# A change to a kernel

A Trainium2 kernel in raw Bass. Each change is traced through the code before it is run; then its result is given, and at the end why.

## The inputs

From the reference program:

~~~python
kernel_name = 'mk_adaln_d2_jaxref_r8_f68f57'
~~~

The reference program's inputs, by name, type and shape:

~~~text
L0_attn_hidden_states: float32 [2, 1024, 128]
L0_attn_Wq: float32 [1024, 128]
L0_attn_Wk: float32 [256, 128]
L0_attn_Wv: float32 [256, 128]
L0_attn_Wo: float32 [128, 1024]
L0_ffn_gate_w: float32 [32, 128]
L0_ffn_w1: float32 [32, 128, 96]
L0_ffn_w3: float32 [32, 128, 96]
L0_ffn_w2: float32 [32, 96, 128]
L0_ffn_e_bias: float32 [32]
L0_c: float32 [2, 128]
L0_wmod: float32 [128, 768]
L1_attn_W_q: float32 [128, 128]
L1_attn_b_q: float32 [128]
L1_attn_W_k: float32 [128, 128]
L1_attn_b_k: float32 [128]
L1_attn_W_v: float32 [128, 128]
L1_attn_b_v: float32 [128]
L1_attn_W_o: float32 [128, 128]
L1_attn_b_o: float32 [128]
L1_ffn_ln1_w: float32 [128]
L1_ffn_ln2_w: float32 [128]
L1_ffn_Wq: float32 [128, 128]
L1_ffn_bq: float32 [128]
L1_ffn_Wk: float32 [128, 32]
L1_ffn_bk: float32 [32]
L1_ffn_Wv: float32 [128, 32]
L1_ffn_bv: float32 [32]
L1_ffn_qn_w: float32 [8]
L1_ffn_kn_w: float32 [8]
L1_ffn_Wg: float32 [8, 8]
L1_ffn_bg: float32 [8]
L1_ffn_Wo: float32 [128, 128]
L1_ffn_bo: float32 [128]
L1_ffn_Wr: float32 [128, 8]
L1_ffn_br: float32 [8]
L1_ffn_W1: float32 [8, 128, 512]
L1_ffn_b1: float32 [8, 512]
L1_ffn_W2: float32 [8, 256, 128]
L1_ffn_b2: float32 [8, 128]
L1_c: float32 [2, 128]
L1_wmod: float32 [128, 768]
~~~

## The kernel

This version passes the check below. Parts that the changes do not touch are left out, as marked.

~~~python
from contextlib import ExitStack
import numpy as np
import concourse.bass as bass
from concourse import mybir
F32 = mybir.dt.float32
F32R = mybir.dt.float32r
BF16 = mybir.dt.bfloat16
U32 = mybir.dt.uint32
ALU = mybir.AluOpType
ACT = mybir.ActivationFunctionType
AX = mybir.AxisListType.X
P = 128
B, S, D = 2, 1024, 128
T = B * S
NT = T // P
NC = T // 512
TPB = S // P
CPB = S // 512
# ... lines 19 to 24 stand in the diff
def column(ap, n, inner):
    return ap.unsqueeze(2).broadcast_to((P, n, inner))
# ... lines 27 to 29 left out
        for ch in range(qt // 4 + 1):
# ... lines 31 to 35 left out
def stage_load(nc, k, a):
    with ExitStack() as c:
        sem = lambda n: c.enter_context(nc.semaphore(n))
        sb = lambda n, s, d=F32: c.enter_context(nc.sbuf_tensor(n, s, d))
        loaded, silu_done, mod_done, chain, masks_ready = (sem("ld_loaded"), sem("ld_silu"), sem("ld_mod"),
                                                           sem("ld_chain"), sem("ld_masks"))
# ... lines 42 to 48 stand in the diff
            (halves[:, :, :], a["halves"]), (cT[:, :, :], a["cT"]), (wmod[:, 0, :], a["wmod"][:, 0, :]), (k.ident[:, :], a["ident"]),
            (masks[:, :, :], a["masks"]), (wmod[:, 1, :], a["wmod"][:, 1, :]),
            (k.x[:, :, :], a["x"].rearrange("b (t p) d -> p (b t) d", p=P)), (k.wv0[:, :], a["wv0"]),
# ... lines 52 to 58 stand in the diff
            (k.wo1[:, :], a["wo1"]), (k.wr[:, :], a["wr"]), (k.b2[:, :], a["b2"]),
        ]
        k.n_params = len(later)
        with nc.Block() as block:
            @block.sync
# ... lines 64 to 69 stand in the diff
            def _(pool):
                nc.gpsimd.memset(k.y[:, :], 0.0)
            @block.scalar
            def _(act):
                act.wait_ge(loaded, 16 * len(first))
                nc.scalar.activation(sig[:, :, :], cT[:, :, :], ACT.Sigmoid).then_inc(silu_done, 1)
            @block.tensor
            def _(pe):
                pe.wait_ge(chain, 2)
                for layer in range(2):
                    for j in range(6):
                        last = nc.tensor.matmul(k.bank(layer)[:, 2 * j:2 * j + 2], wmod[:, layer, j * D:(j + 1) * D],
                                                cT[:, layer, :], start=True, stop=True)
                last.then_inc(mod_done, 1)
            @block.vector
            def _(dve):
                n = [0]
                def link(ins):
                    n[0] += 1
                    ins.then_inc(chain, 1)
                    dve.wait_ge(chain, n[0])
# ... lines 91 to 112 left out
                link(nc.vector.tensor_scalar(big, big, 0.25, None, ALU.max))
                link(nc.vector.tensor_scalar(sign, g, 0.0, 2.0, ALU.is_ge, ALU.mult))
                link(nc.vector.scalar_tensor_tensor(out=g, in0=sign, scalar=-1.0, in1=big,
# ... lines 116 to 122 stand in the diff
    k.ln_used.turns = used.turns + (NC if y is not None else 0)
    k.ln_used.tiles = used.tiles + (NT if tiles else 0)
    st, mv, std, rs, nb = k.ln_st, k.ln_mv, k.ln_std, k.ln_rs, k.ln_nb
    xn = k.tmp0
    sq = k.tmp1_flat
    width = tiles[1] if tiles else 0
    def chunk(ap, ch):
        return ap[:, ch * 512:(ch + 1) * 512]
    def four(ch):
        return slice(4 * ch, 4 * ch + 4)
    with nc.Block() as block:
        if y is None:
            @block.sync
            def _(sp):
                sp.wait_ge(k.params_ld, 16 * k.n_params)
        @block.tensor
        def _(pe):
# ... lines 140 to 146 left out
            def turn_back(ch):
                pe.wait_ge(xn_dve, used.all + ch + 1)
                pe.wait_ge(xn_act, used.all + ch + 1)
# ... lines 150 to 153 left out
            def use(ch):
                w = tiles[0]
                if y is not None and ch == 0:
# ... lines 157 to 169 stand in the diff
                for ch in range(NC):
# ... lines 171 to 178 left out
        def _(dve):
            n = [k.ln_links]
            def link(ins):
                n[0] += 1
                ins.then_inc(chain, 1)
                dve.wait_ge(chain, n[0])
# ... lines 185 to 232 left out
        def _(act):
            def deviation(ch):
                t4 = four(ch)
                act.wait_ge(spread, used.all + ch + 1)
                nc.scalar.activation(std[:, t4], mv[:, t4, 1], ACT.Sqrt, bias=k.eps[:, 0:1]).then_inc(stds, 1)
            def centre(ch):
                act.wait_ge(ready, used.all + ch + 1)
# ... lines 240 to 243 left out
            def out(ch):
                b = ch // CPB
# ... lines 246 to 258 stand in the diff
                    pre(act, ch).then_inc(scaled, 1)
# ... lines 260 to 270 left out
            out(2)
# ... lines 272 to 280 stand in the diff
    hd = 64
# ... lines 282 to 309 left out
    with ExitStack() as c:
        sem = lambda n: c.enter_context(nc.semaphore(name + n))
# ... lines 312 to 315 left out
        q_hi, v_done, m_ready = sem("q_hi"), sem("v_done"), sem("m_ready")
# ... lines 317 to 323 stand in the diff
        m_set = sem("m_set")
# ... lines 325 to 329 left out
        def score_banks(slot):
            first = 2 + 2 * (slot % 2)
# ... lines 332 to 338 left out
        block = c.enter_context(nc.Block())
# ... lines 340 to 562 left out
        def _(sp):
            def load(group):
                kv, par = divmod(group, B)
                if group >= 2:
                    sp.wait_ge(q_hi, NPROJ * (group - 1))
                sp.dma_start(k.wqk[:, par, :], wqk[kv]).then_inc(in_ld[par], 16)
# ... lines 569 to 572 left out
            def rows(group, last):
                row = k.qB[group % 2][hd:hd + 1, :, :].bitcast(F32).rearrange("o h q -> o (h q)")
# ... lines 575 to 584 left out
            def spread(g):
                sp.wait_ge(rec_done, g)
                sp.wait_ge(on_done, REP * g)
# ... lines 588 to 599 stand in the diff
                    spread(g)
                if g + 1 < G:
                    copy_q(g + 1)
                    rows(g + 1, base(g) + NPREP - 1)
                if g:
                    sp.wait_ge(w_free, base(g) + (LAST_FIN + 3 if g + 1 < G else NFIN - 1 + 3))
# ... lines 606 to 612 left out
def stage_attention8(nc, k, name, q_dram, k_dram, o_dram, oT):
    G = NKV * B
    hd = D // NH
    scale = float(hd) ** -0.5
    TERMS = 4 * hd
    CT = P // REP
    UNITS = [(0, kt) for kt in range(4)] + [(1, kt) for kt in range(TPB)]
    NU = len(UNITS)
# ... lines 621 to 659 left out
        last = NU * (G - 1) + 1
# ... lines 661 to 664 left out
    with ExitStack() as c:
        sem = lambda n: c.enter_context(nc.semaphore(name + n))
        s_full, p_done, masked, pv_done = sem("s_full"), sem("p_done"), sem("masked"), sem("pv_done")
        x_full, x_free, folded, turned = sem("x_full"), sem("x_free"), sem("folded"), sem("turned")
        o_copied = sem("o_copied")
        in_ld = [sem("in_ld0"), sem("in_ld1"), sem("in_ld2")]
# ... lines 671 to 676 left out
        Q = [k.qA[0][:, 0:2, :], k.qA[0][:, 2:4, :], k.qA[1][:, 0:2, :]]
# ... lines 678 to 687 left out
        with nc.Block() as block:
# ... lines 689 to 835 left out
            def _(pool):
                nc.gpsimd.memset(k.qA[1][:, :, :].bitcast(F32), 0.0).then_inc(cleared, 1)
                pool.wait_ge(cleared, 1)
                for at in (TERMS, 64 + TERMS):
                    ins = nc.gpsimd.memset(kOne[2][at:at + 1, :].bitcast(F32), 1.0)
                ins.then_inc(cleared, 1)
                for n in range(STEPS):
                    if on_diagonal(n):
                        lo = unit_lo(n)
                        pool.wait_ge(p_done, first_score[n + 1])
                        tile = probs(n)[:, :, lo:lo + P]
                        nc.gpsimd.affine_select(tile, tile, [[0, REP], [1, P]], ALU.is_ge, 0.0, base=0,
                                                channel_multiplier=-1).then_inc(masked, 1)
            @block.sync
            def _(sp):
# ... lines 851 to 909 left out
                sp.wait_ge(o_st, 16 * REP * (G - 1))
                sp.dma_start(oT[:, 0:S], o_dram[:, :, 0:S].rearrange("h d q -> (h d) q")).then_inc(oT_ld, 16)
                gather_sums(G - 1)
                spread(G - 1)
                store(G - 1)
# ... lines 915 to 991 stand in the diff
        ld_up = [sem("ldu0"), sem("ldu1")]
        ld_dn = [sem("ldd0"), sem("ldd1")]
# ... lines 994 to 1000 stand in the diff
        prepared = sem("prepared")
        wUp = sb("wUp", [P, 2, 2 * MT * M])
# ... lines 1003 to 1010 stand in the diff
        wH = [wf[:, par * UP:(par + 1) * UP] for par in range(2)]
        wL = [wf[:, (2 + par) * UP:(3 + par) * UP] for par in range(2)]
        dH = [k.kH[par][0:M, 0:MT * D] for par in range(2)]
        dL = [k.kH[par][0:M, S // 2:S // 2 + MT * D] for par in range(2)]
# ... lines 1015 to 1018 left out
        def acc(ch):
            return k.bank(4 + ch)
# ... lines 1021 to 1028 left out
        with nc.Block() as block:
            @block.sync
            def _(sp):
                def one(x, e):
                    return x[bass.ds(e, 1)].rearrange("o p n -> (o p) n")
# ... lines 1034 to 1036 left out
                def load_down(e, par):
                    sp.dma_start(wD[0:M, par, :], one(wd, e)).then_inc(ld_dn[par], 16)
                def load(e, par):
                    for q in range(parts):
                        sp.dma_start(k.cb[q * M // parts:(q + 1) * M // parts, par, :],
                                     comb_dram[bass.ds(parts * e + q, 1), :].broadcast_to((M // parts, T)))\
                            .then_inc(ld[par], 16)
                    if bias is not None:
                        sp.dma_start(bi[:, par, :], one(bias, e)).then_inc(ld[par], 16)
# ... lines 1046 to 1052 stand in the diff
                        sp.wait_ge(w_low, 2 * (2 * j + par - 1))
                        load_up(2 * j + par, par)
                        load_down(2 * j + par, par)
                        sp.wait_ge(f_full, JOBS * (2 * j + par - 1))
                        load(2 * j + par, par)
            @block.tensor
            def _(pe):
                def up(e, par, i):
# ... lines 1061 to 1066 stand in the diff
                        at = half_ab * MT * M + m * M
                        for r, (w, h) in enumerate(((wH, hH), (wH, hL), (wL, hH))):
                            ins = nc.tensor.matmul(bank[0:M, :], w[par][:, at:at + M], h[:, cols],
                                                   start=(r == 0), stop=(r == 2))
                    ins.then_inc(up_full, 1)
                def down(e, par, i):
                    ch, m = divmod(i, MT)
                    if i == 0:
                        pe.wait_ge(w_low, 2 * e + 2)
# ... lines 1076 to 1078 left out
                    for r, (w, f) in enumerate(((dH, fH), (dH, fL), (dL, fH))):
                        ins = nc.tensor.matmul(acc(ch), w[par][:, m * D:(m + 1) * D], f[0:M, i % 2, :],
# ... lines 1081 to 1093 stand in the diff
                            up(e, par, i + 2)
                        elif not last:
# ... lines 1096 to 1103 left out
            def _(act):
                def split(e, par, half):
                    act.wait_ge(ld_up[par], 32 * (half + 1))
                    nc.scalar.copy(wH[par], wUp[:, par, :]).then_inc(w_high, 1)
                def split_down(e, par, half):
                    act.wait_ge(ld_dn[par], 16 * (half + 1))
                    nc.scalar.copy(dH[par], wD[0:M, par, :]).then_inc(w_high, 1)
                def high(n, i):
# ... lines 1112 to 1129 stand in the diff
                        ga, gb = up_banks(i)
                        if bias is None:
                            ins = nc.scalar.activation(k.gate[0:M, i % 2, :], ga[0:M, :], ACTF)
                        else:
                            ins = nc.scalar.activation(k.gate[0:M, i % 2, :], gb[0:M, :], ACTF,
                                                       bias=bi[0:M, par, MT + m:MT + m + 1])
# ... lines 1136 to 1140 left out
                if b2 is None:
                    for ch in range(NC):
                        act.wait_ge(a_free, 2 + JOBS * (E - 1) + MT * (ch + 1))
                        finish(act, ch, acc(ch))
            @block.gpsimd
# ... lines 1146 to 1160 stand in the diff
                dve.sem_inc(a_free, 2)
                def low(n, i):
# ... lines 1163 to 1175 stand in the diff
                        dve.wait_ge(s_full, n + 1)
                        ga, gb = up_banks(i)
                        gate = k.gate[0:M, i % 2, :]
                        mul = k.gmul[0:M, i % 2, :]
                        if bias is None:
                            nc.vector.tensor_tensor(mul, gb[0:M, :], gate, ALU.mult).then_inc(up_free, 1)
                        else:
                            nc.vector.scalar_tensor_tensor(out=mul, in0=ga[0:M, :], scalar=bi[0:M, par, m:m + 1],
                                                           in1=gate, op0=ALU.add, op1=ALU.mult).then_inc(up_free, 1)
# ... lines 1185 to 1192 stand in the diff
                    dve.wait_ge(prepared, NC)
                    for ch in range(NC):
                        dve.wait_ge(a_free, 2 + JOBS * (E - 1) + MT * (ch + 1))
                        finish(dve, ch, acc(ch))
def stage_linear(nc, k, hT, y):
    with ExitStack() as c:
        sem = lambda n: c.enter_context(nc.semaphore("lin" + n))
        sb = lambda n, s, d=F32: c.enter_context(nc.sbuf_tensor("lin" + n, s, d))
        ones, proj, taken, decayed, kv_full, kv_ready, q_turned, qT_ready = (
            sem(n) for n in ("ones", "proj", "taken", "decayed", "kv_full", "kv_ready", "q_turned", "qT_ready"))
        out_full, den_done, o_copied, rec_done, o_ready, o_turned, oT_ready, y_full = (
            sem(n) for n in ("out_full", "den_done", "o_copied", "rec_done", "o_ready", "o_turned", "oT_ready",
                             "y_full"))
# ... lines 1206 to 1297 left out
def stage_rope(nc, k, qkv, q_dram, k_dram):
    HQK = NH + NKV
    hd = D // NH
    with ExitStack() as c:
        sem = lambda n: c.enter_context(nc.semaphore("rope" + n))
        sb = lambda n, s, d=F32: c.enter_context(nc.sbuf_tensor("rope" + n, s, d))
        chain, rotated, sq_ready, var_ready, std_ready, ready, turned, high, low, stored, padded = (
            sem(n) for n in ("chain", "rotated", "sq", "var", "std", "ready", "turned", "high", "low", "stored", "padded"))
        r = k.rope_out
        sq = k.rope_sq
        ms = sb("ms", [P, 3, NT * HQK])
        tiles = lambda b: slice(b * TPB, (b + 1) * TPB)
# ... lines 1310 to 1316 left out
                def link(ins):
                    n[0] += 1
                    ins.then_inc(chain, 1)
                    dve.wait_ge(chain, n[0])
# ... lines 1321 to 1371 left out
            def _(pe):
                for t in range(NT):
                    if t % TPB == 0:
                        pe.wait_ge(ready, t // TPB + 1)
                    cols = slice((t % 4) * P, (t % 4 + 1) * P)
                    nc.tensor.transpose(k.bank(t // 4)[:, cols], r[:, t, 0:D], k.ident[:, :])
                    ins = nc.tensor.transpose(k.bank(4 + t // 4)[0:32, cols], r[:, t, D:D + 32], k.ident[:, :])
                    if t % 4 == 3:
                        ins.then_inc(turned, 1)
            @block.gpsimd
            def _(pool):
                nc.gpsimd.memset(k.VP[:, :, :, hd:hd + 1], 1.0)
                nc.gpsimd.memset(k.VP[:, :, :, hd + 1:], 0.0).then_inc(padded, 1)
                pool.wait_ge(padded, 1)
                nc.gpsimd.memset(k.qA[0][:, :, :].bitcast(F32), 0.0)
                for stack in (k.kL[0], k.kL[1], k.kH[0], k.kH[1]):
                    ins = nc.gpsimd.memset(stack[:, :].bitcast(F32), 0.0)
                ins.then_inc(padded, 1)
                pool.wait_ge(padded, 2)
                for at in (4 * hd, 64 + 4 * hd):
                    for p in range(2):
                        nc.gpsimd.memset(k.kH[p][at:at + 1, :].bitcast(F32), 1.0)
            @block.sync
            def _(sp):
                for b in range(B):
                    sp.wait_ge(low, 2 * CPB * (b + 1))
                    for part in range(2):
                        cols = slice(part * T + b * S, part * T + (b + 1) * S)
                        for copy in range(2):
                            at = (2 * part + copy) * hd
                            sp.dma_start(k_dram[:, at:at + hd, b * S:(b + 1) * S],
                                         kh[:, cols].bitcast(F32)).then_inc(stored, 16)
                            at = (2 * copy + part) * hd
                            sp.dma_start(q_dram[:, at:at + hd, b * S:(b + 1) * S],
                                         qh[:, cols].bitcast(F32)).then_inc(stored, 16)
                sp.wait_ge(stored, 16 * 8 * B)
def stage_gate(nc, k, hT, oT, h2T, ln, w, bias, logits):
    g = sq = k.tmp1_flat
    E = logits.shape[2]
    with ExitStack() as c:
        sem = lambda n: c.enter_context(nc.semaphore("gate" + n))
        gate_full, gated, prod, out_full, updated = (sem(n) for n in ("full", "gated", "prod", "out", "updated"))
        sums_full, diag_ready, r_full, chain = (sem(n) for n in ("sums", "diag", "rows", "chain"))
        squared, r_std, r_ready = k.ln_sems[13:16]
        def chunk(ap, ch):
            return ap[:, ch * 512:(ch + 1) * 512]
        def by_tile(ch):
            return k.bank(ch)[:, 0:64].rearrange("p (t n) -> p t n", t=4)
        with nc.Block() as block:
# ... lines 1421 to 1455 left out
            def _(act):
                for ch in range(NC):
                    act.wait_ge(gate_full, ch + 1)
                    nc.scalar.activation(chunk(g, ch), k.bank(ch), ACT.Sigmoid, bias=k.col("bg")).then_inc(gated, 1)
                for ch in range(NC):
                    act.wait_ge(updated, ch + 1)
                    nc.scalar.activation(chunk(sq, ch), chunk(hT, ch), ACT.Square).then_inc(squared, 1)
                    act.wait_ge(sums_full, ch + 1)
                    nc.scalar.activation(k.rms_std[:, 4 * ch:4 * ch + 4], by_tile(ch)[:, :, E], ACT.Sqrt,
                                         bias=k.eps[:, 1:2], scale=1.0 / D).then_inc(r_std, 1)
            @block.vector
            def _(dve):
                n = [0]
                def link(ins):
                    n[0] += 1
                    ins.then_inc(chain, 1)
                    dve.wait_ge(chain, n[0])
# ... lines 1473 to 1506 left out
                scale_chunk(2)
# ... lines 1508 to 1514 stand in the diff
            @block.tensor
            def _(pe):
                for t in range(NT):
                    ins = nc.tensor.transpose(k.bank(t // 4)[:, (t % 4) * P:(t % 4 + 1) * P],
                                              y[:, t * P:(t + 1) * P], k.ident[:, :])
                    if t % 4 == 3:
                        ins.then_inc(turned, 1)
            @block.vector
            def _(dve):
                for ch in range(NC):
                    dve.wait_ge(turned, used.turns + ch + 1)
                    t4 = slice(4 * ch, 4 * ch + 4)
                    nc.vector.tensor_tensor(k.x[:, t4, :], k.bank(ch).rearrange("p (t d) -> p t d", t=4),
                                            k.x[:, t4, :], ALU.add).then_inc(added, 1)
            @block.sync
            def _(sp):
                for ch in range(NC):
# ... lines 1532 to 1538 stand in the diff
    k = Core()
    with ExitStack() as c:
        sb = lambda n, s, d=F32: c.enter_context(nc.sbuf_tensor(n, s, d))
        k.ps = c.enter_context(nc.psum_tensor("ps", [P, 8 * 512], F32))
        k.bank = lambda i: k.ps[:, i * 512:(i + 1) * 512]
        k.x = sb("x_res", [P, NT, D])
        k.hT = sb("hT", [P, T])
        k.y = sb("y", [P, T])
        k.cT = k.y
# ... lines 1548 to 1553 left out
        k.rB = sb("rB", [P, REP * S])
# ... lines 1555 to 1562 left out
        k.cb = shared[:, 0:4 * S].rearrange("p (s q) -> p s q", s=2)
        k.gate = PTf[:, 0:S].rearrange("p (s q) -> p s q", s=2)
        k.gmul = PTf[:, S:2 * S].rearrange("p (s q) -> p s q", s=2)
        k.hid = shared[:, 6 * S:7 * S].rearrange("p (s q) -> p s q", s=2)
# ... lines 1567 to 1569 left out
        k.oU_flat = oUf[:, 0:T]
# ... lines 1571 to 1577 left out
        k.wqk = sb("wqk", [P, 2, 3 * P])
# ... lines 1579 to 1584 left out
        k.ident = sb("ident", [P, P])
        k.ident_bf = sb("ident_bf", [P, P], BF16)
        k.masks = sb("masks", [P, 2, P], BF16)
        k.halves = sb("halves", [P, 2, 2, P], BF16)
# ... lines 1589 to 1595 stand in the diff
        k.rows = sb("rows", [P, sum(n for _, n in ROWS)])
        k.one_col = sb("one_col", [P, 1])
        k.ones = sb("ones", [P, P])
# ... lines 1599 to 1606 stand in the diff
        k.lin_wo = sb("lin_wo", [P, D])
# ... lines 1608 to 1611 left out
        k.b2 = sb("b2", [8, D])
        k.logits = sb("logits", [P, NT, 32])
        starts = {}
        at = 0
# ... lines 1616 to 1618 left out
        k.row = lambda nme: k.rows[:, starts[nme][0]:starts[nme][0] + starts[nme][1]]
        k.col = lambda nme: k.cols[:, COLS.index(nme):COLS.index(nme) + 1]
        k.mod_col = lambda layer, j, b: k.mod[:, layer, j, b:b + 1]
        dram = lambda n, s: nc.dram_tensor(n, s, F32, kind="Internal").ap()
        comb0, comb1 = dram("comb0", (96, T)), dram("comb1", (8, T))
        q_dram, k_dram = dram("q_split", (NH, 32, T)), dram("k_split", (NKV, 32, T))
# ... lines 1625 to 1634 stand in the diff
        def store_v(dve, t, bank):
# ... lines 1636 to 1641 left out
        def store_logits(E, bias):
            def store(dve, t, bank):
                o = k.logits[:, t, 0:E]
                if bias is None:
                    return nc.vector.tensor_copy(o, bank)
# ... lines 1647 to 1656 stand in the diff
            return nc.vector.scalar_tensor_tensor(out=ffn_qkv[:, t, :], in0=bank, scalar=k.rms_r[:, t:t + 1],
                                                  in1=k.row("ffn_b"), op0=ALU.mult, op1=ALU.add)
        stage_ln(nc, k, "n3", k.hT, m1(4), m1(3), k.y, None, (k.ffn_w[:, :], 192, store_qkv), rms=k.col("ln1"))
        stage_rope(nc, k, ffn_qkv, q_dram, k_dram)
# ... lines 1661 to 1667 stand in the diff
        def finish1(dve, ch, acc):
# ... lines 1669 to 1675 stand in the diff
    i = np.arange(P)
    hd = D // NH
    masks = np.zeros((P, 2, P), f)
# ... lines 1679 to 1682 left out
    for part in range(2):
        rows = slice(part * 64, (part + 1) * 64)
        halves[:, 0, part, :] = np.tile(np.eye(P, dtype=f)[rows], (2, 1))
        halves[:, 1, part, :] = np.tile(masks[rows, 1, :], (2, 1))
    dec = np.exp(-pos / f(S)).astype(f).reshape(TPB, P).T
    inv = (1.0 / f(10000.0) ** (np.arange(0, hd, 2, dtype=f) / f(hd))).astype(f)
# ... lines 1689 to 1697 stand in the diff
def packed(w):
    return w.transpose(1, 0, 2).reshape(D, 24, P).transpose(1, 0, 2)
def layout(inp):
    g = {n: np.asarray(v) for n, v in inp.items()}
    t = lambda n: g[n].T
    cols = {"lin_bo": g["L1_attn_b_o"], "bg": np.tile(g["L1_ffn_bg"], NH), "ffn_bo": g["L1_ffn_bo"],
            "ln1": g["L1_ffn_ln1_w"], "ln2": g["L1_ffn_ln2_w"],
            "q_w": np.tile(g["L1_ffn_qn_w"], NH), "k_w": np.tile(g["L1_ffn_kn_w"], NH)}
    rows = {"e_bias": g["L0_ffn_e_bias"],
# ... lines 1707 to 1711 left out
    wqk = np.concatenate([wk, wk, wq], axis=2).transpose(1, 0, 2)
# ... lines 1713 to 1745 left out
~~~

## The check

Each version is built for the chip and then run in the instruction-level simulator with its race detector on. The run must end, and the outputs must be finite and agree with the reference within bounds. A version can fail by a data race, a semaphore race, a deadlock, NaN or inf, wrong values, a read of memory that it has not written, or a refusal by the build. The simulator fills memory that was never written with NaN and refuses most reads of bytes that still belong to an earlier tile. The race detector takes semaphore waits and drains, with what follows from them, as order. Queue order serves between TensorE's matmuls and transposes, except in the row-tile case below; on another engine it does not order a compute instruction's write after an earlier compute instruction's read, whatever the distance. It also counts as data races, when nothing orders them, two engines on one PSUM bank and 32-partition quadrant, reads included; two matmuls from different row tiles of one tiling mode into one bank and quadrant; and two Pool instructions in which different Q7 cores both read or both write the same 16 partitions, the cores being counted from each operand's start partition. A wait on an engine's compute instruction covers its earlier compute instructions. Most reads of SBUF or PSUM bytes last written under another tensor's name are refused, padding included.

## Change 1, to the kernel above

~~~diff
--- before.py
+++ after.py
@@ -19,6 +19,8 @@
 NH, NKV = 16, 4
 REP = NH // NKV
 MASKED = -1e30
+ABSENT = -3e38
+CHOSEN = 3e38
 LN_EPS, RMS_EPS = 1e-5, 1e-6
 class Core:
     pass
@@ -42,7 +44,7 @@
         cT = sb("cT", [P, 2, B])
         sig = sb("cT_sig", [P, 2, B])
         wmod = sb("wmod", [P, 2, 6 * D])
-        masks = sb("masks_f32", [P, 2, P])
+        masks = k.rB[:, 4 * P:6 * P].rearrange("p (a n) -> p a n", a=2)
         halves = k.rB[:, 0:4 * P].rearrange("p (a n) -> p a n", a=4)
         tmp = sb("mod_tmp", [P, 3, 8])
         first = [
@@ -52,7 +54,7 @@
         ]
         later = [
             (k.dec[:, :], a["dec"]), (k.rope[:, :, :, :], a["rope"]),
-            (k.iota[:, :], a["iota"]), (k.headmask[:, :], a["headmask"]), (k.headsel[:, :], a["headsel"]),
+            (k.sel[:, :, :], a["sel"]), (k.headmask[:, :], a["headmask"]), (k.headsel[:, :], a["headsel"]),
             (k.cols[:, :], a["cols"]), (k.rows[:, :], a["rows"].broadcast_to((P, k.rows.shape[1]))),
             (k.gate0[:, :], a["gate0"]), (k.lin_w[:, :], a["lin_w"]),
             (k.lin_wo[:, :], a["lin_wo"]), (k.ffn_w[:, :], a["ffn_w"]), (k.wg[:, :], a["wg"]),
@@ -64,6 +66,8 @@
             def _(sp):
                 for dst, src in first:
                     sp.dma_start(dst, src).then_inc(loaded, 16)
+                for group in range(2):
+                    sp.dma_start(k.wqk[:, group, :], a["wqk0"][0]).then_inc(k.a0_in[group], 16)
                 for dst, src in later:
                     sp.dma_start(dst, src).then_inc(k.params_ld, 16)
             @block.gpsimd
@@ -116,7 +120,7 @@
                                                     op0=ALU.add, op1=ALU.mult))
 def stage_ln(nc, k, name, dst, scale, shift, y=None, pre=None, tiles=None, rms=None):
     (chain, scaled, turned, added, spread, stds, ready, xn_dve, xn_act, back, out_full, tile_full, tile_taken,
-     squared, r_std, r_ready) = k.ln_sems
+     squared, r_std, r_ready, summed) = k.ln_sems
     used = k.ln_used
     k.ln_used = Core()
     k.ln_used.all = used.all + NC
@@ -157,13 +161,13 @@
                     pe.wait_ge(added, used.turns + NC)
                 pe.wait_ge(out_full, used.all + ch + 1)
                 if rms:
-                    pe.wait_ge(squared, ch + 1)
+                    for t in range(4 * ch, 4 * ch + 4):
+                        ins = nc.tensor.transpose(k.bank(4 + ch)[:, (t % 4) * P:(t % 4 + 1) * P],
+                                                  dst[:, t * P:(t + 1) * P], k.ident[:, :])
+                    ins.then_inc(squared, 1)
                 for t in range(4 * ch, 4 * ch + 4):
                     if ch:
                         pe.wait_ge(tile_taken, used.tiles + t - 3)
-                    if rms:
-                        nc.tensor.matmul(k.bank(t % 4)[:, width:width + 1], sq[:, t * P:(t + 1) * P],
-                                         k.one_col[:, :], start=True, stop=True)
                     nc.tensor.matmul(k.bank(t % 4)[:, 0:width], dst[:, t * P:(t + 1) * P], w,
                                      start=True, stop=True, skip_group_check=True).then_inc(tile_full, 1)
             if y is not None:
@@ -246,13 +250,14 @@
                 act.wait_ge(back, used.all + ch + 1)
                 nc.scalar.activation(chunk(dst, ch), k.bank(4 + ch), ACT.Identity, bias=shift(b),
                                      scale=scale(b)).then_inc(out_full, 1)
-                if rms:
-                    act.wait_ge(out_full, used.all + ch + 1)
-                    nc.scalar.activation(chunk(sq, ch), chunk(dst, ch), ACT.Square).then_inc(squared, 1)
             def rms_deviation(ch):
-                act.wait_ge(tile_full, used.tiles + 4 * ch + 4)
-                sums = k.ps[:, 0:4 * 512].rearrange("p (t n) -> p t n", t=4)[:, :, width]
-                nc.scalar.activation(k.rms_std[:, four(ch)], sums, ACT.Sqrt, bias=k.eps[:, 1:2],
+                act.wait_ge(squared, ch + 1)
+                for t in range(4 * ch, 4 * ch + 4):
+                    ins = nc.scalar.activation(sq[:, t * P:(t + 1) * P], k.bank(4 + ch)[:, (t % 4) * P:(t % 4 + 1) * P],
+                                               ACT.Square, accum_out=k.rms_sum[:, t:t + 1])
+                ins.then_inc(summed, 1)
+                act.wait_ge(summed, ch + 1)
+                nc.scalar.activation(k.rms_std[:, four(ch)], k.rms_sum[:, four(ch)], ACT.Sqrt, bias=k.eps[:, 1:2],
                                      scale=1.0 / D).then_inc(r_std, 1)
             if pre:
                 for ch in range(NC):
@@ -272,9 +277,10 @@
             if rms:
                 rms_deviation(1)
             centre(3)
+            if rms:
+                rms_deviation(2)
             out(3)
             if rms:
-                rms_deviation(2)
                 rms_deviation(3)
 def stage_attention64(nc, k, name, hT, wqk, wo, y):
     G = NKV * B
@@ -317,7 +323,7 @@
         qb_ld = [sem("qb_ld0"), sem("qb_ld1")]
         masked = sem("masked")
         m_row = [sem("m_row0"), sem("m_row1")]
-        in_ld = [sem("in_ld0"), sem("in_ld1")]
+        in_ld = k.a0_in
         wo_ld, sum_ld, rec_done, rec_st, rec_ld = (sem(n) for n in (
             "wo_ld", "sum_ld", "rec_done", "rec_st", "rec_ld"))
         on_done = sem("on_done")
@@ -588,12 +594,11 @@
                 sp.dma_start(rec_dram.rearrange("o (p j) -> (o p) j", p=P), k.rs[:, :]).then_inc(rec_st, 16)
                 sp.wait_ge(rec_st, 16 * g)
                 sp.dma_start(k.rB[0:hd, :], rec_dram.broadcast_to((hd, REP * S))).then_inc(rec_ld, 16)
-            load(0)
             copy_q(0)
             rows(0, NPREP - 1)
             load_wo(0)
             for g in range(G):
-                if g + 1 < G:
+                if 0 < g < G - 1:
                     load(g + 1)
                 if g:
                     gather_sums(g)
@@ -915,77 +920,7 @@
                 sp.wait_ge(o_st, 16 * REP * G)
                 sp.dma_start(oT[:, S:T], o_dram[:, :, S:T].rearrange("h d q -> (h d) q")).then_inc(oT_ld, 16)
                 sp.wait_ge(oT_ld, 32)
-def stage_combine(nc, k, name, E, logits, comb_dram, gated, e_bias):
-    with ExitStack() as c:
-        sem = lambda n: c.enter_context(nc.semaphore(name + n))
-        sb = lambda n, s, d=F32: c.enter_context(nc.sbuf_tensor(name + n, s, d))
-        chain, scored, weights, turned, copied, stored = (
-            sem(n) for n in ("chain", "scored", "weights", "turned", "copied", "stored"))
-        score = sb("score", [P, NT, E])
-        comb = sb("comb", [P, NT, E])
-        copies = comb_dram.shape[0] // E
-        pick = sb("pick", [P, NT, E])
-        top = sb("top", [P, NT, 8])
-        at = sb("at", [P, NT, 8], U32)
-        atf = sb("atf", [P, NT, 8])
-        tot = sb("tot", [P, 2, NT])
-        K = 4 if gated else 1
-        with nc.Block() as block:
-            if gated:
-                @block.scalar
-                def _(act):
-                    nc.scalar.activation(score[:, :, :], logits[:, :, :], ACT.Sigmoid).then_inc(scored, 1)
-            @block.vector
-            def _(dve):
-                n = [0]
-                def link(ins):
-                    n[0] += 1
-                    ins.then_inc(chain, 1)
-                    dve.wait_ge(chain, n[0])
-                ranked = logits
-                if gated:
-                    dve.wait_ge(scored, 1)
-                    bias = e_bias.unsqueeze(1).broadcast_to((P, NT, E))
-                    link(nc.vector.tensor_tensor(logits[:, :, :], score[:, :, :], bias, ALU.add))
-                for t in range(NT):
-                    ins = nc.vector.max(top[:, t, :], ranked[:, t, :])
-                link(ins)
-                for t in range(NT):
-                    ins = nc.vector.max_index(at[:, t, :], top[:, t, :], ranked[:, t, :])
-                link(ins)
-                link(nc.vector.tensor_copy(atf[:, :, :], at[:, :, :]))
-                iota = k.iota[:, 0:E].unsqueeze(1).broadcast_to((P, NT, E))
-                for r in range(K):
-                    o = comb if r == 0 else pick
-                    link(nc.vector.tensor_tensor(o[:, :, :], iota, atf[:, :, r:r + 1].broadcast_to((P, NT, E)),
-                                                 ALU.is_equal))
-                    if r:
-                        link(nc.vector.tensor_tensor(comb[:, :, :], comb[:, :, :], pick[:, :, :], ALU.add))
-                if gated:
-                    link(nc.vector.tensor_tensor(comb[:, :, :], comb[:, :, :], score[:, :, :], ALU.mult))
-                    link(nc.vector.tensor_reduce(tot[:, 0, :], comb[:, :, :], AX, ALU.add))
-                    link(nc.vector.reciprocal(tot[:, 1, :], tot[:, 0, :]))
-                    link(nc.vector.tensor_tensor(comb[:, :, :], comb[:, :, :], column(tot[:, 1, :], NT, E), ALU.mult))
-                nc.vector.tensor_copy(pick[:, 0, :], comb[:, 0, :]).then_inc(weights, 1)
-                for ch in range(NC):
-                    dve.wait_ge(turned, ch + 1)
-                    nc.vector.tensor_copy(k.cT[0:E, ch * 512:(ch + 1) * 512], k.bank(ch)[0:E, :]).then_inc(copied, 1)
-            @block.tensor
-            def _(pe):
-                pe.wait_ge(weights, 1)
-                for t in range(NT):
-                    ins = nc.tensor.transpose(k.bank(t // 4)[0:E, (t % 4) * P:(t % 4 + 1) * P], comb[:, t, :],
-                                              k.ident[:, :])
-                    if t % 4 == 3:
-                        ins.then_inc(turned, 1)
-            @block.sync
-            def _(sp):
-                sp.wait_ge(copied, NC)
-                rows = comb_dram.rearrange("(e r) t -> e r t", r=copies)
-                for r in range(copies):
-                    sp.dma_start(rows[:, r, :], k.cT[0:E, :]).then_inc(stored, 16)
-                sp.wait_ge(stored, 16 * copies)
-def stage_experts(nc, k, name, E, M, MT, hT, wa, wb, wd, bias, comb_dram, b2, finish, prepare=None):
+def stage_experts(nc, k, name, E, M, MT, hT, wa, wb, wd, bias, comb_dram, b2, finish, choose, prepare=None):
     with ExitStack() as c:
         sem = lambda n: c.enter_context(nc.semaphore(name + n))
         sb = lambda n, s, d=F32: c.enter_context(nc.sbuf_tensor(name + n, s, d))
@@ -994,7 +929,6 @@
         ld = [sem("ld0"), sem("ld1")]
         h_high, h_low = sem("h_high"), sem("h_low")
         w_high, w_low = sem("w_high"), sem("w_low")
-        passed = sem("passed")
         f_full, f_high = sem("f_full"), sem("f_high")
         up_full, up_free = sem("up_full"), sem("up_free")
         s_full, a_full, a_free = sem("s_full"), sem("a_full"), sem("a_free")
@@ -1003,8 +937,15 @@
         wD = sb("wD", [P, 2, MT * D])
         bi = sb("bias", [P, 2, 2 * MT])
         JOBS = NC * MT
-        parts = comb_dram.shape[0] // E
+        parts = 4 if choose.gated else 1
         NLD = 16 * (parts + (bias is not None))
+        CE, logits = choose.E, choose.logits
+        scored, weights, turned, copied, stored, rows_full, rows_taken, links = (
+            sem(n) for n in ("scored", "weights", "turned", "copied", "stored", "rows_full", "rows_taken", "links"))
+        score, comb = (k.oU_flat[:, i * NT * CE:(i + 1) * NT * CE].rearrange("p (t e) -> p t e", t=NT)
+                       for i in range(2))
+        top = sb("top", [P, NT, 8])
+        tot = sb("tot", [P, 2, NT])
         UP = 2 * MT * M
         hH, hL = (k.qA[0][:, 2 * i:2 * i + 2, :].rearrange("p s q -> p (s q)") for i in range(2))
         wf = k.qA[1][:, :, :].rearrange("p s q -> p (s q)")
@@ -1046,7 +987,14 @@
                 for e in range(2):
                     load_up(e, e)
                     load_down(e, e)
-                load(0, 0)
+                if bias is not None:
+                    sp.dma_start(bi[:, 0, :], one(bias, 0)).then_inc(ld[0], 16)
+                sp.wait_ge(copied, NC)
+                copies = comb_dram.shape[0] // CE
+                rows = comb_dram.rearrange("(e r) t -> e r t", r=copies)
+                for r in range(copies):
+                    sp.dma_start(rows[:, r, :], k.cT[0:CE, :]).then_inc(stored, 16)
+                sp.wait_ge(stored, 16 * copies)
                 load(1, 1)
                 with sp.Fori(1, E // 2) as j:
                     for par in range(2):
@@ -1061,6 +1009,8 @@
                     ch, m = divmod(i, MT)
                     if i == 0:
                         pe.wait_ge(w_low, 2 * e + 1)
+                    if isinstance(e, int) and e == 0 and m == 0:
+                        pe.wait_ge(h_low, ch + 1)
                     pe.wait_ge(up_free, JOBS * e + i + 1)
                     cols = slice(ch * 512, (ch + 1) * 512)
                     for half_ab, bank in enumerate(up_banks(i)):
@@ -1081,13 +1031,24 @@
                                                start=(opens and r == 0), stop=(closing and r == 2),
                                                skip_group_check=True)
                     ins.then_inc(a_free, 1)
+                up(0, 0, 0)
+                pe.wait_ge(weights, 1)
+                for t in range(NT):
+                    ins = nc.tensor.transpose(acc(t // 4)[0:CE, (t % 4) * P:(t % 4 + 1) * P], comb[:, t, :],
+                                              k.ident[:, :])
+                    if t % 4 == 3:
+                        ins.then_inc(turned, 1)
+                for ch in range(NC):
+                    if ch == 1:
+                        up(0, 0, 1)
+                    pe.wait_ge(copied, ch + 1)
+                    nc.tensor.matmul(acc(ch), k.sel[0:CE, choose.sel, :], k.cT[0:CE, ch * 512:(ch + 1) * 512],
+                                     start=True, stop=True, skip_group_check=True).then_inc(rows_full, 1)
                 if b2 is not None:
                     for ch in range(NC):
+                        pe.wait_ge(rows_taken, ch + 1)
                         nc.tensor.matmul(acc(ch), b2[:, :], k.cT[0:E, ch * 512:(ch + 1) * 512],
                                          start=True, stop=False, skip_group_check=True)
-                pe.wait_ge(h_low, NC)
-                up(0, 0, 0)
-                up(0, 0, 1)
                 def expert(e, par, half, first=False, last=False):
                     for i in range(JOBS):
                         if i + 2 < JOBS:
@@ -1112,18 +1073,25 @@
                     act.wait_ge(f_full, n + 1)
                     act.wait_ge(a_free, n + 1)
                     nc.scalar.copy(fH[0:M, i % 2, :], k.hid[0:M, i % 2, :]).then_inc(f_high, 1)
-                split(0, 0, 0)
-                split_down(0, 0, 0)
                 for ch in range(NC):
                     cols = slice(ch * 512, (ch + 1) * 512)
                     nc.scalar.copy(hH[:, cols], hT[:, cols]).then_inc(h_high, 1)
+                    if ch == 0 and choose.gated:
+                        nc.scalar.activation(score[:, :, :], logits[:, :, :], ACT.Sigmoid).then_inc(scored, 1)
+                    if ch == 0:
+                        split(0, 0, 0)
+                        split_down(0, 0, 0)
+                if MT > 1:
+                    for ch in range(NC):
+                        act.wait_ge(rows_full, ch + 1)
+                        nc.scalar.copy(k.cb[:, 0, ch * 512:(ch + 1) * 512], acc(ch)).then_inc(rows_taken, 1)
                 def expert(e, par, half, first=False, last=False):
                     if bias is not None:
-                        act.wait_ge(ld[par], NLD * (half + 1))
+                        act.wait_ge(ld[par], NLD * (half + 1) if par else NLD * half + 16)
                     for i in range(JOBS):
                         m = i % MT
                         act.wait_ge(up_full, JOBS * e + i + 1)
-                        if i == 1 and not last:
+                        if i == 0 and not last:
                             split(e + 1, 1 - par, half + par)
                         if i == 3 and not last:
                             split_down(e + 1, 1 - par, half + par)
@@ -1146,15 +1114,12 @@
             def _(pool):
                 def low(n, out, whole, high):
                     pool.wait_ge(w_high, n + 1)
-                    pool.sem_inc(passed, 1)
                     nc.gpsimd.tensor_tensor(out, whole, high.bitcast(F32), ALU.subtract).then_inc(w_low, 1)
+                low(0, wL[0], wUp[:, 0, :], wH[0])
+                low(1, dL[0], wD[0:M, 0, :], dH[0])
                 if b2 is not None:
                     for ch in range(NC):
                         prepare(pool, ch).then_inc(prepared, 1)
-                with pool.Fori(0, E // 2) as j:
-                    for par in range(2):
-                        low(4 * j + 2 * par, wL[par], wUp[:, par, :], wH[par])
-                        low(4 * j + 2 * par + 1, dL[par], wD[0:M, par, :], dH[par])
             @block.vector
             def _(dve):
                 dve.sem_inc(up_free, 2)
@@ -1163,13 +1128,51 @@
                     dve.wait_ge(f_high, n + 1)
                     nc.vector.tensor_tensor(fL[0:M, i % 2, :], k.hid[0:M, i % 2, :], fH[0:M, i % 2, :].bitcast(F32),
                                             ALU.subtract).then_inc(a_full, 1)
-                for ch in range(NC):
+                def low_part(ch):
                     cols = slice(ch * 512, (ch + 1) * 512)
                     dve.wait_ge(h_high, ch + 1)
                     nc.vector.tensor_tensor(hL[:, cols], hT[:, cols], hH[:, cols].bitcast(F32), ALU.subtract)\
                         .then_inc(h_low, 1)
+                n_links = [0]
+                def link(ins):
+                    n_links[0] += 1
+                    ins.then_inc(links, 1)
+                    dve.wait_ge(links, n_links[0])
+                def low_weights(n, out, whole, high):
+                    dve.wait_ge(w_high, n + 1)
+                    nc.vector.tensor_tensor(out, whole, high.bitcast(F32), ALU.subtract).then_inc(w_low, 1)
+                low_part(0)
+                if choose.gated:
+                    dve.wait_ge(scored, 1)
+                    link(nc.vector.tensor_tensor(logits[:, :, :], score[:, :, :],
+                                                 choose.e_bias.unsqueeze(1).broadcast_to((P, NT, CE)), ALU.add))
+                for t in range(NT):
+                    ins = nc.vector.max(top[:, t, :], logits[:, t, :])
+                link(ins)
+                link(nc.vector.memset(top[:, :, choose.K:8], ABSENT))
+                for t in range(NT):
+                    ins = nc.vector.match_replace(comb[:, t, :], top[:, t, :], logits[:, t, :], CHOSEN)
+                link(ins)
+                if choose.gated:
+                    link(nc.vector.scalar_tensor_tensor(out=comb[:, :, :], in0=comb[:, :, :], scalar=CHOSEN,
+                                                        in1=score[:, :, :], op0=ALU.is_equal, op1=ALU.mult))
+                    link(nc.vector.tensor_reduce(tot[:, 0, :], comb[:, :, :], AX, ALU.add))
+                    link(nc.vector.reciprocal(tot[:, 1, :], tot[:, 0, :]))
+                    nc.vector.tensor_tensor(comb[:, :, :], comb[:, :, :], column(tot[:, 1, :], NT, CE), ALU.mult)\
+                        .then_inc(weights, 1)
+                else:
+                    nc.vector.tensor_scalar(comb[:, :, :], comb[:, :, :], CHOSEN, None, ALU.is_equal)\
+                        .then_inc(weights, 1)
+                for ch in range(NC):
+                    if ch + 1 < NC:
+                        low_part(ch + 1)
+                    dve.wait_ge(turned, ch + 1)
+                    nc.vector.tensor_copy(k.cT[0:CE, ch * 512:(ch + 1) * 512], acc(ch)[0:CE, :]).then_inc(copied, 1)
                 def expert(e, par, half, first=False, last=False):
-                    dve.wait_ge(ld[par], NLD * (half + 1))
+                    if not first:
+                        dve.wait_ge(ld[par], NLD * (half + 1) if par else NLD * half + 16 * (bias is not None))
+                    elif bias is not None:
+                        dve.wait_ge(ld[0], 16)
                     for i in range(JOBS):
                         ch, m = divmod(i, MT)
                         n = JOBS * e + i
@@ -1185,8 +1188,19 @@
                         if i or not first:
                             low(n - 1, i + 1)
                         dve.wait_ge(up_free, n + 3)
-                        nc.vector.tensor_tensor(k.hid[0:M, i % 2, :], mul, k.cb[0:M, par, ch * 512:(ch + 1) * 512],
-                                                ALU.mult).then_inc(f_full, 1)
+                        rows = k.cb[0:M, par, ch * 512:(ch + 1) * 512]
+                        if first and MT == 1:
+                            dve.wait_ge(rows_full, ch + 1)
+                            rows = acc(ch)
+                        elif first and m == 0:
+                            dve.wait_ge(rows_taken, ch + 1)
+                        nc.vector.tensor_tensor(k.hid[0:M, i % 2, :], mul, rows, ALU.mult).then_inc(f_full, 1)
+                        if i == 0 and first:
+                            dve.wait_ge(w_low, 2)
+                        if i == 0 and not last:
+                            low_weights(2 * e + 2, wL[1 - par], wUp[:, 1 - par, :], wH[1 - par])
+                        if i == 3 and not last:
+                            low_weights(2 * e + 3, dL[1 - par], wD[0:M, 1 - par, :], dH[1 - par])
                 pairs(dve, expert)
                 low(JOBS * E - 1, 1)
                 if b2 is not None:
@@ -1508,7 +1522,7 @@
                 scale_chunk(3)
 def stage_finish(nc, k, y, out):
     with ExitStack() as c:
-        stored = c.enter_context(nc.semaphore("fin_stored"))
+        stored = k.params_ld
         turned, added, used = k.ln_sems[2], k.ln_sems[3], k.ln_used
         rows = out.rearrange("b (t p) d -> p (b t) d", p=P)
         with nc.Block() as block:
@@ -1532,7 +1546,7 @@
                     t4 = slice(4 * ch, 4 * ch + 4)
                     sp.wait_ge(added, used.turns + ch + 1)
                     sp.dma_start(rows[:, t4, :], k.x[:, t4, :]).then_inc(stored, 16)
-                sp.wait_ge(stored, 16 * NC)
+                sp.wait_ge(stored, 16 * (k.n_params + NC))
 COLS = ["lin_bo", "bg", "ffn_bo", "ln1", "ln2", "q_w", "k_w"]
 ROWS = [("e_bias", 32), ("lin_b", 3 * D), ("ffn_b", 192), ("br", 8)]
 def program(nc, a, out):
@@ -1589,7 +1603,7 @@
         k.mod = sb("mod", [P, 2, 6, B])
         k.dec = sb("dec", [P, TPB])
         k.rope = sb("rope", [P, 2, TPB, 4])
-        k.iota = sb("iota", [P, 32])
+        k.sel = sb("sel", [32, 2, P])
         k.headmask = sb("headmask", [P, D])
         k.headsel = sb("headsel", [P, NH])
         k.cols = sb("cols", [P, len(COLS)])
@@ -1599,8 +1613,8 @@
         k.eps = sb("eps", [P, 2])
         k.ln_st = sb("ln_st", [P, NT, 6])
         k.ln_mv = sb("ln_mv", [P, NT, 2])
-        k.ln_std, k.ln_rs, k.ln_nb, k.rms_std, k.rms_r = (
-            sb(n, [P, NT]) for n in ("ln_std", "ln_rs", "ln_nb", "rms_std", "rms_r"))
+        k.ln_std, k.ln_rs, k.ln_nb, k.rms_std, k.rms_r, k.rms_sum = (
+            sb(n, [P, NT]) for n in ("ln_std", "ln_rs", "ln_nb", "rms_std", "rms_r", "rms_sum"))
         k.wv0 = sb("wv0", [P, 256])
         k.gate0 = sb("gate0", [P, 32])
         k.lin_w = sb("lin_w", [P, 3 * D])
@@ -1625,10 +1639,11 @@
         o_dram = dram("o_heads", (NH, 8, T))
         k.ln_sems = [c.enter_context(nc.semaphore("ln_" + n)) for n in (
             "chain", "scaled", "turned", "added", "spread", "stds", "ready", "xn_dve", "xn_act", "back", "out",
-            "tile_full", "tile_taken", "squared", "r_std", "r_ready")]
+            "tile_full", "tile_taken", "squared", "r_std", "r_ready", "summed")]
         k.ln_used = Core()
         k.ln_used.all = k.ln_used.turns = k.ln_used.tiles = k.ln_links = 0
         k.params_ld = c.enter_context(nc.semaphore("params_ld"))
+        k.a0_in = [c.enter_context(nc.semaphore("a0in_ld" + n)) for n in "01"]
         stage_load(nc, k, a)
         m0 = lambda j: (lambda b: k.mod_col(0, j, b))
         m1 = lambda j: (lambda b: k.mod_col(1, j, b))
@@ -1647,10 +1662,14 @@
                 return nc.vector.tensor_tensor(o, bank, bias, ALU.add)
             return store
         stage_ln(nc, k, "n1", k.hT, m0(4), m0(3), k.y, scale_y, (k.gate0[:, :], 32, store_logits(32, None)))
-        stage_combine(nc, k, "c0", 32, k.logits, comb0, True, k.row("e_bias"))
+        choose0, choose1 = Core(), Core()
+        choose0.E, choose0.K, choose0.gated, choose0.sel = 32, 4, True, 0
+        choose0.logits, choose0.e_bias = k.logits, k.row("e_bias")
+        choose1.E, choose1.K, choose1.gated, choose1.sel = 8, 1, False, 1
+        choose1.logits = k.logits[:, :, 0:8]
         def finish0(act, ch, acc):
             nc.scalar.activation(k.y[:, ch * 512:(ch + 1) * 512], acc, ACT.Identity, scale=k.mod_col(0, 5, ch // CPB))
-        stage_experts(nc, k, "e0", 24, P, 1, k.hT, a["w1"], a["w3"], a["w2"], None, comb0, None, finish0)
+        stage_experts(nc, k, "e0", 24, P, 1, k.hT, a["w1"], a["w3"], a["w2"], None, comb0, None, finish0, choose0)
         stage_ln(nc, k, "n2", k.hT, m1(1), m1(0), k.y)
         stage_linear(nc, k, k.hT, k.y)
         def store_qkv(dve, t, bank):
@@ -1661,7 +1680,6 @@
         stage_attention8(nc, k, "a1", q_dram, k_dram, o_dram, k.tmp0_flat)
         h2T = k.rB_flat
         stage_gate(nc, k, k.hT, k.tmp0_flat, h2T, k.col("ln2"), k.wr[:, :], k.row("br"), k.logits[:, :, 0:8])
-        stage_combine(nc, k, "c1", 8, k.logits[:, :, 0:8], comb1, False, None)
         def prepare1(pool, ch):
             hc = k.hT[:, ch * 512:(ch + 1) * 512]
             return nc.gpsimd.tensor_scalar(hc, hc, k.mod_col(1, 5, ch // CPB), None, ALU.mult)
@@ -1669,7 +1687,7 @@
             cols = slice(ch * 512, (ch + 1) * 512)
             nc.vector.scalar_tensor_tensor(out=k.y[:, cols], in0=acc, scalar=k.mod_col(1, 5, ch // CPB),
                                            in1=k.hT[:, cols], op0=ALU.mult, op1=ALU.add)
-        stage_experts(nc, k, "e1", 8, P, 2, h2T, a["W1a"], a["W1b"], a["W2"], a["b1"], comb1, k.b2, finish1, prepare1)
+        stage_experts(nc, k, "e1", 8, P, 2, h2T, a["W1a"], a["W1b"], a["W2"], a["b1"], comb1, k.b2, finish1, choose1, prepare1)
         stage_finish(nc, k, k.y, out)
 def constants():
     f = np.float32
@@ -1689,9 +1707,12 @@
     ang = (pos[:, None] * inv[None, :]).astype(f)
     rope = np.stack([np.cos(ang), np.sin(ang)]).astype(f).reshape(2, TPB, P, hd // 2).transpose(2, 0, 1, 3)
     head = i // hd
+    sel = np.zeros((32, 2, P), f)
+    sel[i // 96, 0, i] = 1.0
+    sel[0, 1, :] = 1.0
     return {
         "ident": np.eye(P, dtype=f), "masks": masks, "halves": halves.reshape(P, 4, P), "dec": dec, "rope": rope,
-        "iota": np.tile(np.arange(32, dtype=f), (P, 1)),
+        "sel": sel,
         "headmask": (head[:, None] == head[None, :]).astype(f),
         "headsel": (head[:, None] == np.arange(NH)[None, :]).astype(f),
     }
~~~

### Trace

1. Inventory, in diff order.
- Constants `ABSENT`, `CHOSEN`.
- `stage_load`: `masks` becomes `k.rB[:, 4P:6P]`; `iota` gives way to `sel`; two early DMAs fill `k.wqk` on `k.a0_in`.
- `stage_ln`, rms path: PE transposes into bank 4+ch; ACT squares with `accum_out` into `rms_sum`; new `summed`; `rms_deviation(2)` moves before `out(3)`.
- Attention64: `in_ld = k.a0_in`, first two loads dropped.
- `stage_combine` is removed and folded into `stage_experts`: `score` and `comb` in `oU_flat`, `top`, `tot`, transposes and row matmuls in banks 4..7, eight semaphores, `passed` dropped, weight low parts moved from Pool to DVE.
- `stage_finish` counts on `params_ld`.
- Allocations, `choose0`/`choose1`, and the `sel` constant.

2. `masks`: halves take columns 0..511 of `rB`, masks 512..767 of 4096, so they are disjoint. The DMA counts in `first` as before. Later users of `rB` are in later blocks.

3. `k.wqk`: groups 0 and 1 both have kv = 0 (divmod by B = 2), so `a["wqk0"][0]` is right for both slots if `wqk` is `a["wqk0"]`; that call is left out. Each `a0_in` gets 16, as `load(0)` and `load(1)` gave. The loop now loads group 2 at g=1 and group G-1 at g=G-2; nothing is skipped or doubled.

4. The rms path. Can PE overwrite bank 4+ch while ACT reads it in `out`? PE waits `out_full` ch+1, incremented by that very read. It then increments `squared`, and ACT waits ch+1 before reading the bank. The four accumulators land in `rms_sum[:, t]`; `summed` on the last covers the earlier ones, and `act.wait_ge(summed, ch + 1)` closes the read. Each `rms_sum` column is written before it is read. `sq` now has no reader. `squared` still ends the stage at 4, and `k.ln_sems[13:16]` still names the same three semaphores, `summed` being appended as index 16.

5. Does moving `rms_deviation(2)` before `out(3)` lock? It needs `squared` 3, which PE gives at the start of `use(2)`, after `out_full` 3 from `out(2)`. `use(1)` before it needs tiles 0..3 taken, which needs deviation 0, already issued. If PE places `turn_back(3)` first, it needs `centre(3)`, also earlier on ACT. No cycle in either order. The old ACT wait on `tile_full` is gone. The DVE store's own wait is in left-out lines; nothing printed shows it relying on ACT.

6. The selector. Layer 0 has 24 blocks of 128 over 32 experts of 96, with `copies` = 3. Block 0 used DRAM rows 0..3, hence experts 0,0,0,1 in 32-partition parts: partitions 0..95 take expert 0, 96..127 expert 1. `sel[i // 96, 0, i]` gives exactly that. Layer 1 takes expert 0 on all partitions through `sel[0, 1, :]`. Sizes: `sel[0:32]` or `sel[0:8]` against `cT[0:CE]`, output [128, 512], one bank.

7. Top-k. `max` gives eight values; places K..7 become -3e38 after a link; `match_replace` marks the K matches with 3e38 after another link. With gating, `is_equal` times score, sum, reciprocal and product form the weights, the first three linked and the product incrementing `weights`. Without gating, `is_equal` gives 1. Both sides of the comparison are the same fp32 constant, and finite.

8. Startup order. ACT: hH chunk 0, sigmoid, splits, chunks 1..3. DVE: `low_part(0)`, routing, `weights`. PE: `up(0,0,0)` needs `w_low` 1 (Pool, after `w_high` 1), `h_low` 1 and `up_free` 1. PE then transposes all tiles. For ch=0 it waits `copied` 1; before ch=1, `up(0,0,1)` needs at most `h_low` 2, which DVE issues before its wait on `turned` 1. DVE never waits on `rows_full` before all four copies. SP waits `copied` 4. No cycle. If `pairs` passes integer 0 for the first expert, later `up` calls wait `h_low` 3 and 4; its body is left out.

9. Could banks 4..7 collide? The DVE copy out of `acc(ch)` ends in `copied` ch+1 before PE's row matmul there. For MT=1, DVE reads `acc(ch)` after `rows_full` ch+1; `down(0, ch)` consumes the f value derived from that read, through `f_full`, `f_high` and `a_full`. For MT=2, ACT copies `acc(ch)` to `cb[:, 0]`, and `b2` waits `rows_taken` ch+1. Each handover is ordered. The Trainium skill allows VectorE one PSUM tensor input; `mul` is SBUF and `rows` the only PSUM input.

10. `ld` counts. Layer 0: NLD = 64; `ld[0]` gets nothing for expert 0, so expert 2 waits 64·1+0. Layer 1: NLD = 32; 16 from the bias, then expert 2 waits 48. Par 1 waits NLD·(half+1), matching `load(1,1)`. The DRAM rows are stored and waited for before that load. Reloading `cb[0]` waits `f_full` JOBS, after every expert 0 read.

11. Two engines now increment `w_low`: a semaphore race? Pool gives 1 and 2; DVE waits `w_low` 2 before its first increment, so values 3 onward are DVE's in order. Closed by `if i == 0 and first: dve.wait_ge(w_low, 2)`.

12. `split` moved to i == 0. It overwrites `wH[1-par]`, last read by `up` of expert e-1. ACT has waited `up_full` JOBS·e+1, and the Trainium skill says matmuls complete in program order. DVE's `wL` write follows via `w_high`. At i == 3, `up_full` JOBS·e+4 puts all downs of e-1 behind. PE's `up(e+1, 0)` needs `w_low` 2e+3, from DVE at i == 0; with JOBS = 4, PE issues it at i == 2. SP's reload of `wUp` for expert 2 waits `w_low` 2, then 4 for expert 3. No lock.

13. `score` and `comb` take 1024 of the 2048 columns of `oU_flat`. Both are written before they are read. Whether fH or fL share those bytes is in left-out lines; their first writes come after `turned` and `copied`, so after the PE reads of `comb`. Finish: `params_ld` stands at 16·n_params, then 16·NC are added and the sum is waited for.

14. Space: `sel` and `rms_sum` add about 1 KiB per partition, `top` and `tot` about 0.6 KiB; no total can be formed. The riskiest access is the DVE read of `acc(ch)` as rows for expert 0, closed by `rows_full` ch+1 before it and the `a_full` chain after. No traced step yields a fault, so the forecast is a pass, with the remaining doubt in the left-out lines.

Verdict before the run: it passes the check (chance of passing: 77 in 100).

### Result

The version passed the check. It also gave the right result on a Trainium2 chip.

## Why change 1 passed

A near version failed with a data race:

~~~text
RaceCondition: Single-core race (core 0)
READ(kH0) without proper synchronization with prior op WRITE(kH0) which is Pool instruction #275, but this READ is only synchronized with Pool instructions through #274.
Prior Instruction I-5397 :  PL TensorTensor wait:S[e0w_high]>=2 out=[dt.float32r@kH0_set+512:[[1024, 128], [1, 128]]] in=[dt.float32@e0wD_set:[[256, 128], [1, 128]], dt.float32@kH0_set:[[1024, 128], [1, 128]]] op=AluOpType.subtract  update:S[e0w_low]++1
[cut]
~~~

From that version to this one:

~~~diff
--- before.py
+++ after.py
@@ -1196,4 +1196,6 @@
                             dve.wait_ge(rows_taken, ch + 1)
                         nc.vector.tensor_tensor(k.hid[0:M, i % 2, :], mul, rows, ALU.mult).then_inc(f_full, 1)
+                        if i == 0 and first:
+                            dve.wait_ge(w_low, 2)
                         if i == 0 and not last:
                             low_weights(2 * e + 2, wL[1 - par], wUp[:, 1 - par, :], wH[1 - par])
~~~

The easiest place to break was `w_low`. The change moves the weight low parts after the first two from Pool to DVE, so two engines now raise one semaphore. Pool gives 1 with `low(0, wL[0], ...)` and 2 with `low(1, dL[0], ...)`. Then DVE must give 3 with `low_weights(2 * e + 2, ...)`. PE's `down` waits `w_low` at `2 * e + 2`, which is 2 for expert 0, and takes that as proof that `dL[0]` is written.

`dve.wait_ge(w_low, 2)` makes DVE hold its first increment until both Pool increments are in. The near version lacks only this line. There DVE's wait on `w_high` at 3 says nothing of Pool's second subtract, which only needs `w_high` 2. One Pool increment plus one DVE increment can then make 2.

The message fits: the unprotected write is I-5397, Pool #275, the subtract into `kH0_set+512` that updates `e0w_low`, and the read is covered only through #274. The printed part does not name the reader; likely it is PE's `down` matmul on `dL[0]`. Before the change Pool made every increment in order. The rule, from the code and the message: a count proves a particular write only if no other increment can stand in for it.

The trace in hindsight. Step 11 decided it: it asks whether two engines on `w_low` race and closes that with the line the near version lacks. It did not name the reader at stake, `down` on `dL[0]`. Step 14 called the `acc(ch)` read the riskiest; the near run shows that the `w_low` handover also fails once its line is gone. Recounted: 64 and 48 for expert 2's `ld[0]`, 4 and 8 for `JOBS` in the two layers, `w_low` 2 and 4 for the reloads. Steps 3, 5, 8, 9 and 13 lean in part on left-out lines: the `wqk` argument, PE order, `pairs`, the waits in `down`, where fH and fL live. The pass settles these for the check, and the chip run gave the right result.

To carry over. When part of a series of increments on one semaphore moves to another engine, check for each waiter whether the new engine's first increment can replace a pending one of the old engine, and find the wait that forbids it.
